# A change to a kernel

A Trainium2 kernel in Tile for eight cores. Each change is traced through the code before it is run; then its result is given, and at the end why.

## The inputs

From the reference program:

~~~python
kernel_name = 'mk_adj_resnorm_d4_adj_512_bc7d25'
~~~

The reference program's inputs, by name, type and shape, before any split over the cores:

~~~text
x: bfloat16 [128, 128, 512]
adj: bfloat16 [128, 128, 128]
L0_gnn_kernel: bfloat16 [512, 512]
L0_gnn_bias: bfloat16 [512]
L1_gnn_W_qk: bfloat16 [128, 512]
L1_gnn_W_v: bfloat16 [512, 512]
L2_gnn_W: bfloat16 [512, 1024]
L3_gnn_W: bfloat16 [512, 512]
L3_gnn_b: bfloat16 [512]
~~~

## The kernel

This version passes the check below.

~~~python
from concourse import bass, mybir
from concourse.libnrt import PhysicalAddress, get_dma_mask_from_physical, logical_to_physical_core_id
from concourse.masks import make_identity
BF = mybir.dt.bfloat16
F32 = mybir.dt.float32
ALU = mybir.AluOpType
ACTF = mybir.ActivationFunctionType
X = mybir.AxisListType.X
NB = 16
G = 2
N = 128
D = 512
C = D // 128
def input_shard_spec():
    every = ("core_a", "core_b", "hbm")
    return {"x": (every, None, None), "adj": (every, None, None)}
def kernel(tc, ins, outs):
    nc = tc.nc
    x, adj = ins["x"], ins["adj"]
    out = outs[0]
    groups = NB // G
    import contextlib
    with contextlib.ExitStack() as ctx:
        const = ctx.enter_context(tc.tile_pool(name="const", bufs=1))
        big = ctx.enter_context(tc.tile_pool(name="big", bufs=1))
        raw = ctx.enter_context(tc.tile_pool(name="raw", bufs=1))
        work = ctx.enter_context(tc.tile_pool(name="work", bufs=2))
        psum = ctx.enter_context(tc.psum_pool(name="psum", bufs=2))
        ident = const.tile([128, 128], BF, name="ident")
        make_identity(nc, ident[:])
        identf = const.tile([128, 128], F32, name="identf")
        nc.vector.tensor_copy(identf[:], ident[:])
        nhalf = const.tile([128, G], F32, name="nhalf")
        nc.vector.memset(nhalf[:], -0.5)
        onescol = const.tile([128, 1], BF, name="onescol")
        nc.vector.memset(onescol[:], 1.0)
        sel0 = const.tile([128, 128], BF, name="sel0")
        nc.vector.memset(sel0[:], 0.0)
        nc.vector.memset(sel0[0:1, :], 1.0)
        b0 = const.tile([128, D], BF, name="b0")
        nc.vector.memset(b0[:], 0.0)
        adj_t = [big.tile([128, G, 128], BF, name=f"adj{g}") for g in range(groups)]
        x_t = [big.tile([128, G, D], BF, name=f"x{g}") for g in range(groups)]
        k0 = const.tile([128, C, D], BF, name="k0")
        w3 = const.tile([128, C, D], BF, name="w3")
        wv_raw = raw.tile([128, C, D], BF, name="wv_raw")
        w2_raw = raw.tile([128, C, 2 * D], BF, name="w2_raw")
        wqk_raw = raw.tile([128, D], BF, name="wqk_raw")
        b3 = const.tile([128, D], BF, name="b3")
        def load_adj(g, eng):
            eng.dma_start(out=adj_t[g][:], in_=adj[g * G:(g + 1) * G].rearrange("b n m -> n b m"))
        def load_x(g, eng):
            eng.dma_start(out=x_t[g][:], in_=x[g * G:(g + 1) * G].rearrange("b n f -> n b f"))
        load_adj(0, nc.sync)
        nc.scalar.dma_start(out=wqk_raw[:], in_=ins["L1_gnn_W_qk"][:, :])
        load_x(0, nc.sync)
        nc.scalar.dma_start(out=wv_raw[:], in_=ins["L1_gnn_W_v"].rearrange("(c p) d -> p c d", p=128))
        nc.sync.dma_start(out=k0[:], in_=ins["L0_gnn_kernel"].rearrange("(c p) o -> p c o", p=128))
        nc.scalar.dma_start(out=b0[0:1, :], in_=ins["L0_gnn_bias"][:].unsqueeze(0))
        load_adj(1, nc.scalar)
        load_x(1, nc.sync)
        nc.sync.dma_start(out=w2_raw[:], in_=ins["L2_gnn_W"].rearrange("(c p) d -> p c d", p=128))
        load_adj(2, nc.sync)
        load_x(2, nc.sync)
        nc.sync.dma_start(out=b3[:], in_=ins["L3_gnn_b"][:].unsqueeze(0).broadcast_to([128, D]))
        nc.sync.dma_start(out=w3[:], in_=ins["L3_gnn_W"].rearrange("(c p) o -> p c o", p=128))
        for g in range(3, groups):
            load_adj(g, nc.sync)
            load_x(g, nc.sync)
        wvT = const.tile([128, C, D], BF, name="wvT")
        wqkT = const.tile([128, C, 128], BF, name="wqkT")
        w2T = const.tile([128, 2 * C, D], BF, name="w2T")
        flip = [0]
        def evac(dst, src):
            flip[0] ^= 1
            if flip[0]:
                nc.vector.tensor_copy(dst, src)
            else:
                nc.scalar.copy(dst, src)
        def weight_T(dst, src_of):
            p = psum.tile([128, C, 128], BF, tag="tp", name="wt_ps")
            for j in range(C):
                nc.tensor.transpose(p[:, j, :], src_of(j), ident[:])
            evac(dst, p[:])
        def weights_l1():
            weight_T(wqkT[:], lambda j: wqk_raw[:, j * 128:(j + 1) * 128])
            for c in range(C):
                weight_T(wvT[:, c, :].rearrange("p (j e) -> p j e", j=C),
                         lambda j: wv_raw[:, j, c * 128:(c + 1) * 128])
        def weights_l2():
            for c in range(2 * C):
                weight_T(w2T[:, c, :].rearrange("p (j e) -> p j e", j=C),
                         lambda j: w2_raw[:, j, c * 128:(c + 1) * 128])
        anT = [big.tile([128, G, 128], BF, name=f"anT{g}") for g in range(groups)]
        ajT = [big.tile([128, G, 128], BF, name=f"ajT{g}") for g in range(groups)]
        degc = [big.tile([128, G], F32, name=f"degc{g}") for g in range(groups)]
        rs = [big.tile([128, G], F32, name=f"rs{g}") for g in range(groups)]
        def bc(ap):
            return ap.unsqueeze(2).broadcast_to([128, G, 128])
        def rsqrt(dst, src, scale, bias):
            n = src.shape[1]
            t = work.tile([128, G], F32, tag="lg", bufs=4, name="lg")
            nc.gpsimd.tensor_scalar(t[:, 0:n], src, scale, bias, ALU.mult, ALU.add)
            nc.gpsimd.tensor_tensor(dst, t[:, 0:n], nhalf[:, 0:n], ALU.pow)
        pre = {}
        def prep(g):
            a = adj_t[g]
            eng = nc.vector if g == 0 else nc.gpsimd
            deg = work.tile([128, G], F32, name="deg")
            nc.vector.tensor_reduce(out=deg[:], in_=a[:], axis=X, op=ALU.add)
            dh = work.tile([128, G], F32, name="dh")
            rsqrt(dh[:], deg[:], 1.0, 1.0)
            dg = work.tile([128, G], F32, name="dg")
            nc.vector.tensor_scalar(dg[:], deg[:], 1e-6, None, ALU.max)
            nc.vector.tensor_scalar(degc[g][:], dg[:], 0.125, None, ALU.mult)
            rdeg = work.tile([128, G], F32, name="rdeg")
            nc.vector.reciprocal(rdeg[:], dg[:])
            ah = work.tile([128, G, 128], BF, name="ah")
            eng.tensor_tensor(ah[:], a[:], ident[:].unsqueeze(1).broadcast_to([128, G, 128]), ALU.add)
            ahd = work.tile([128, G, 128], BF, name="ahd")
            eng.tensor_tensor(ahd[:], ah[:], bc(dh[:]), ALU.mult)
            ajn = work.tile([128, G, 128], BF, name="ajn")
            eng.tensor_tensor(ajn[:], a[:], bc(rdeg[:]), ALU.mult)
            pre[g] = ahd, ajn, dh
        def prep_an(g):
            ahd, _, dh = pre[g]
            p = psum.tile([128, G, 128], BF, tag="tp", name="an_ps")
            for j in range(G):
                nc.tensor.transpose(p[:, j, :], ahd[:, j, :], ident[:])
            nc.vector.tensor_tensor(anT[g][:], p[:], bc(dh[:]), ALU.mult)
        def prep_aj(g):
            _, ajn, _ = pre[g]
            p2 = psum.tile([128, G, 128], BF, tag="tp", name="aj_ps")
            for j in range(G):
                nc.tensor.transpose(p2[:, j, :], ajn[:, j, :], ident[:])
            nc.scalar.copy(ajT[g][:], p2[:])
        def prep_rs(g):
            p3 = psum.tile([128, G], F32, tag="sm", name="rs_ps")
            for j in range(G):
                nc.tensor.matmul(p3[:, j:j + 1], lhsT=anT[g][:, j, :], rhs=onescol[:], start=True, stop=True)
            nc.vector.tensor_copy(rs[g][:], p3[:])
        class LN:
            def __init__(self, name):
                self.h = work.tile([128, G, D], BF, tag="h", bufs=6, name="h")
                self.sum = work.tile([128, G], F32, tag="sum", bufs=7, name="sum")
                self.nm = work.tile([128, G], F32, tag="nm", bufs=7, name="nm")
                self.ssq = work.tile([128, G], F32, tag="ssq", bufs=7, name="ssq")
                self.rstd = work.tile([128, G], F32, tag="rstd", bufs=7, name="rstd")
            def residual(self, j, in0, scalar, op0, in1):
                nc.vector.scalar_tensor_tensor(self.h[:, j, :], in0, scalar, in1, op0, ALU.add,
                                               accum_out=self.sum[:, j:j + 1])
            def finish(self, dst_of, per=G, after=None):
                for k in range(0, G, per):
                    sl = slice(k, k + per)
                    nc.vector.tensor_scalar(self.nm[:, sl], self.sum[:, sl], -1.0 / D, None, ALU.mult)
                    for j in range(k, k + per):
                        junk = work.tile([128, D], BF, tag="junk", bufs=2, name="junk")
                        nc.scalar.activation(junk[:], self.h[:, j, :], ACTF.Square, bias=self.nm[:, j:j + 1],
                                             accum_out=self.ssq[:, j:j + 1])
                    rsqrt(self.rstd[:, sl], self.ssq[:, sl], 1.0 / D, 1e-5)
                    for j in range(k, k + per):
                        nc.vector.tensor_scalar(dst_of(j), self.h[:, j, :], self.nm[:, j:j + 1],
                                                self.rstd[:, j:j + 1], ALU.add, ALU.mult)
                    if after is not None:
                        after(k, per)
        cur = {g: x_t[g] for g in range(groups)}
        def new_x():
            return work.tile([128, G, D], BF, tag="xn", bufs=9, name="xn")
        def agg_T(xj, aT, on_act):
            p = psum.tile([128, C, 128], F32, tag="ag", name="ag_ps")
            for c in range(C):
                nc.tensor.matmul(p[:, c, :], lhsT=xj[:, c * 128:(c + 1) * 128], rhs=aT, start=True, stop=True)
            s = work.tile([128, C, 128], BF, tag="agT", bufs=3, name="agT")
            (nc.scalar.copy if on_act else nc.vector.tensor_copy)(s[:], p[:])
            return s
        def x_T(xj, tag, bufs):
            p = psum.tile([128, C, 128], BF, tag="tp", name="xT_ps")
            for c in range(C):
                nc.tensor.transpose(p[:, c, :], xj[:, c * 128:(c + 1) * 128], ident[:])
            s = work.tile([128, C, 128], BF, tag=tag, bufs=bufs, name="xT")
            nc.vector.tensor_copy(s[:], p[:])
            return s
        lns, lhs, xT1, qks, wgs, wsm, ens = {}, {}, {}, {}, {}, {}, {}
        def norm(key, g):
            xn = new_x()
            lns.pop((key, g)).finish(lambda j: xn[:, j, :])
            cur[g] = xn
        def l0a(g, j):
            lhs[0, g, j] = agg_T(cur[g][:, j, :], anT[g][:, j, :], True)
        def l0b(g, j):
            if j == 0:
                lns[0, g] = LN("l0")
            a = lhs.pop((0, g, j))
            p = psum.tile([128, D], F32, tag="po", name="po")
            for c in range(C):
                nc.tensor.matmul(p[:], lhsT=a[:, c, :], rhs=k0[:, c, :], start=(c == 0), stop=False)
            nc.tensor.matmul(p[:], lhsT=sel0[:], rhs=b0[:], start=False, stop=True)
            lns[0, g].residual(j, p[:], 0.0, ALU.max, cur[g][:, j, :])
            if j == G - 1:
                norm(0, g)
        def l1t(g, j):
            xT1[g, j] = x_T(cur[g][:, j, :], "xT1", 5)
        def l1q(g, j):
            t = xT1[g, j]
            p = psum.tile([128, 128], F32, tag="sm", name="qk_ps")
            for c in range(C):
                nc.tensor.matmul(p[:], lhsT=t[:, c, :], rhs=wqkT[:, c, :], start=(c == 0), stop=(c == C - 1))
            qk = work.tile([128, 128], BF, tag="qk", bufs=4, name="qk")
            nc.scalar.copy(qk[:], p[:])
            qks[g, j] = qk
        def l1k(g, j):
            if j == 0:
                wgs[g] = work.tile([128, G], F32, tag="wg", bufs=2, name="wg")
            qk = qks.pop((g, j))
            p2 = psum.tile([128, 64], F32, tag="sm", name="ak_ps")
            nc.tensor.matmul(p2[:], lhsT=ajT[g][:, j, :], rhs=qk[:, 64:128], start=True, stop=True)
            jk = work.tile([128, 64], F32, tag="jk", bufs=2, name="jk")
            nc.vector.scalar_tensor_tensor(jk[:], p2[:], degc[g][:, j:j + 1], qk[:, 0:64], ALU.mult, ALU.mult,
                                           accum_out=wgs[g][:, j:j + 1])
        def l1s(g):
            pT = psum.tile([G, 128], F32, tag="sm", name="pT")
            nc.tensor.matmul(pT[:], lhsT=wgs[g][:], rhs=identf[:], start=True, stop=True)
            nmx = work.tile([G, 1], F32, tag="nmx", name="nmx")
            nc.vector.tensor_reduce(out=nmx[:], in_=pT[:], axis=X, op=ALU.max, negate=True)
            e = work.tile([G, 128], F32, tag="e", name="e")
            es = work.tile([G, 1], F32, tag="es", name="es")
            nc.scalar.activation(e[:], pT[:], ACTF.Exp, bias=nmx[:], accum_out=es[:])
            er = work.tile([G, 1], F32, tag="er", name="er")
            nc.vector.reciprocal(er[:], es[:])
            en = work.tile([G, 128], F32, tag="en", name="en")
            nc.vector.tensor_scalar(en[:], e[:], er[:], None, ALU.mult)
            ens[g] = en
        def l1w(g):
            pw = psum.tile([128, G], F32, tag="sm", name="pw")
            nc.tensor.matmul(pw[:], lhsT=ens.pop(g)[:], rhs=identf[0:G, 0:G], start=True, stop=True)
            w = work.tile([128, G], F32, tag="wsm", bufs=3, name="wsm")
            nc.vector.tensor_copy(w[:], pw[:])
            wsm[g] = w
        def l1v(g, j):
            if j == 0:
                lns[1, g] = LN("l1")
            t = xT1.pop((g, j))
            p = psum.tile([128, D], F32, tag="po", name="po")
            for c in range(C):
                nc.tensor.matmul(p[:], lhsT=t[:, c, :], rhs=wvT[:, c, :], start=(c == 0), stop=(c == C - 1))
            lns[1, g].residual(j, p[:], wsm[g][:, j:j + 1], ALU.mult, cur[g][:, j, :])
            if j == G - 1:
                norm(1, g)
        def l2a(g, j):
            xj = cur[g][:, j, :]
            lhs[2, g, j] = x_T(xj, "xT2", 3), agg_T(xj, ajT[g][:, j, :], True)
        def l2b(g, j):
            if j == 0:
                lns[2, g] = LN("l2")
            t, a = lhs.pop((2, g, j))
            p = psum.tile([128, D], F32, tag="po", name="po")
            for c in range(C):
                nc.tensor.matmul(p[:], lhsT=t[:, c, :], rhs=w2T[:, c, :], start=(c == 0), stop=False)
            for c in range(C):
                nc.tensor.matmul(p[:], lhsT=a[:, c, :], rhs=w2T[:, C + c, :], start=False, stop=(c == C - 1))
            lns[2, g].residual(j, p[:], 0.0, ALU.max, cur[g][:, j, :])
            if j == G - 1:
                norm(2, g)
        def l3a(g, j):
            xj = cur[g][:, j, :]
            rb = work.tile([128, D], BF, tag="rb", bufs=2, name="rb")
            nc.gpsimd.tensor_scalar(rb[:], b3[:], rs[g][:, j:j + 1], 0.0, ALU.mult, ALU.add)
            xb = work.tile([128, D], BF, tag="xb", bufs=2, name="xb")
            nc.gpsimd.tensor_tensor(xb[:], rb[:], xj, ALU.add)
            lhs[3, g, j] = agg_T(xj, anT[g][:, j, :], True), xb
        def l3b(g, j):
            if j == 0:
                lns[3, g] = LN("l3")
            a, xb = lhs.pop((3, g, j))
            p = psum.tile([128, D], F32, tag="po", name="po")
            for c in range(C):
                nc.tensor.matmul(p[:], lhsT=a[:, c, :], rhs=w3[:, c, :], start=(c == 0), stop=(c == C - 1))
            lns[3, g].residual(j, p[:], 1.0, ALU.mult, xb[:])
            if j == G - 1:
                y = yout[g]
                lns.pop((3, g)).finish(lambda j: y[:, j, :], per=1 if g == groups - 1 else G,
                                       after=lambda k, per: ship(g, k, per))
        yout = x_t
        dram = ctx.enter_context(tc.tile_pool(name="dram", bufs=1, space=bass.MemoryType.DRAM))
        in_dram = 4
        land = [dram.tile([7, G, N, D], BF, name=f"land{g}") if g < in_dram else
                big.tile([128, 7, G, D], BF, name=f"land{g}") for g in range(groups)]
        cc = ctx.enter_context(tc.collective(replica_groups=[list(range(8))],
                                             shared_outs=[t[:] for t in land], sems=groups + 1))
        def phys_of(logical, pa):
            return logical_to_physical_core_id(logical % 128, pa.node_id, trn_type="TRN2")
        def ship(g, k, per):
            recv = cc.sems[g + (k > 0)]
            sl = slice(k, k + per)
            b0_ = g * G + k
            for arm in tc.SwitchCoreId([mybir.EngineType.Pool, mybir.EngineType.SP], n=512):
                rank = arm.logical % 8
                root = arm.logical - rank
                pa = arm.pa
                tgt = phys_of(root, pa)
                if rank:
                    dst = (land[g][rank - 1, sl].rearrange("b n f -> n b f") if g < in_dram
                           else land[g][:, rank - 1, sl])
                    cc.remote_dma(dst, yout[g][:, sl], remote_sem=recv, pid=tgt % 8, routing_id=pa.rid,
                                  dma_engine_mask=get_dma_mask_from_physical(pa.phys, tgt))
                else:
                    cc.wait_entry_barrier(synchronizes=[land[g][:]])
                    nc.sync.dma_start(out=out[b0_:b0_ + per].rearrange("b n f -> n b f"), in_=yout[g][:, sl])
                    total = sum(bin(get_dma_mask_from_physical(phys_of(root + r, pa), pa.phys)).count("1")
                                for r in range(1, 8))
                    got = land[g][:, sl] if g < in_dram else land[g][:, :, sl]
                    cc.wait_inc(recv, total, acquire=[got])
                    for r in range(1, 8):
                        b = r * NB + b0_
                        if g < in_dram:
                            nc.sync.dma_start(out=out[b:b + per], in_=land[g][r - 1, sl])
                        else:
                            nc.sync.dma_start(out=out[b:b + per].rearrange("b n f -> n b f"),
                                              in_=land[g][:, r - 1, sl])
        heavy = []
        ok = lambda g: 0 <= g < groups
        for t in range(groups + 3):
            a, b, c, d = t, t - 1, t - 2, t - 3
            lead = []
            if ok(b):
                lead = [[(l1t, b, 0), (l1t, b, 1)], [(l1q, b, 0), (l1q, b, 1)], [(l1k, b, 0), (l1k, b, 1)], [(l1s, b)]]
            slot = []
            if ok(a):
                slot += [((l0b, a, j), (l0a, a, j)) for j in range(G)]
            if ok(c):
                slot += [((l2b, c, j), (l2a, c, j)) for j in range(G)]
            nv = len(slot)
            if ok(b):
                slot += [((l1v, b, j), None) for j in range(G)]
            if ok(d):
                slot += [((l3b, d, j), (l3a, d, j)) for j in range(G)]
            now = [[] for _ in slot]
            for i, items in enumerate(lead):
                now[min(i, nv)] += items
            if ok(b):
                now[nv] += [(l1w, b)]
            if ok(t + 1):
                now[-1] += [(prep_an, t + 1), (prep_aj, t + 1), (prep_rs, t + 1)]
            if t == 1:
                now[1] += [(weights_l2,)]
            heavy += [(h, l, n) for (h, l), n in zip(slot, now)]
        def run(item):
            item[0](*item[1:])
        with tc.manual_schedule(engines={mybir.EngineType.PE}):
            prep(0)
            weights_l1()
            prep_an(0)
            prep_aj(0)
            prep_rs(0)
            prep(1)
            run(heavy[0][1])
            for i, (h, _, now) in enumerate(heavy):
                if h[0] is l0b and h[2] == 0 and ok(h[1] + 2):
                    prep(h[1] + 2)
                for item in now:
                    run(item)
                if i + 1 < len(heavy) and heavy[i + 1][1] is not None:
                    run(heavy[i + 1][1])
                run(h)
~~~

## The check

Each version is built for the chip and then run in the instruction-level simulator with its race detector on. The run must end, and the outputs must be finite and agree with the reference within bounds. A version can fail by a data race, a semaphore race, a deadlock, NaN or inf, wrong values, a read of memory that it has not written, or a refusal by the build. The simulator fills memory that was never written with NaN and refuses most reads of bytes that still belong to an earlier tile. Tile gives a tile its slot at its first write; tiles of one tag take their slots in the order in which the code first writes them, while other ready work may be reordered; a deadlock over slots is found when the kernel is built.

## Change 1, to the kernel above

~~~diff
--- before.py
+++ after.py
@@ -38,7 +38,6 @@
         nc.vector.memset(sel0[:], 0.0)
         nc.vector.memset(sel0[0:1, :], 1.0)
         b0 = const.tile([128, D], BF, name="b0")
-        nc.vector.memset(b0[:], 0.0)
         adj_t = [big.tile([128, G, 128], BF, name=f"adj{g}") for g in range(groups)]
         x_t = [big.tile([128, G, D], BF, name=f"x{g}") for g in range(groups)]
         k0 = const.tile([128, C, D], BF, name="k0")
@@ -52,19 +51,21 @@
         def load_x(g, eng):
             eng.dma_start(out=x_t[g][:], in_=x[g * G:(g + 1) * G].rearrange("b n f -> n b f"))
         load_adj(0, nc.sync)
-        nc.scalar.dma_start(out=wqk_raw[:], in_=ins["L1_gnn_W_qk"][:, :])
-        load_x(0, nc.sync)
-        nc.scalar.dma_start(out=wv_raw[:], in_=ins["L1_gnn_W_v"].rearrange("(c p) d -> p c d", p=128))
+        load_x(0, nc.scalar)
         nc.sync.dma_start(out=k0[:], in_=ins["L0_gnn_kernel"].rearrange("(c p) o -> p c o", p=128))
-        nc.scalar.dma_start(out=b0[0:1, :], in_=ins["L0_gnn_bias"][:].unsqueeze(0))
-        load_adj(1, nc.scalar)
+        nc.scalar.dma_start(out=b0[:], in_=ins["L0_gnn_bias"][:].unsqueeze(0).broadcast_to([128, D]))
+        load_adj(1, nc.sync)
+        nc.sync.dma_start(out=wqk_raw[:], in_=ins["L1_gnn_W_qk"][:, :])
         load_x(1, nc.sync)
-        nc.sync.dma_start(out=w2_raw[:], in_=ins["L2_gnn_W"].rearrange("(c p) d -> p c d", p=128))
+        nc.sync.dma_start(out=wv_raw[:], in_=ins["L1_gnn_W_v"].rearrange("(c p) d -> p c d", p=128))
         load_adj(2, nc.sync)
         load_x(2, nc.sync)
+        nc.sync.dma_start(out=w2_raw[:], in_=ins["L2_gnn_W"].rearrange("(c p) d -> p c d", p=128))
+        load_adj(3, nc.sync)
+        load_x(3, nc.sync)
         nc.sync.dma_start(out=b3[:], in_=ins["L3_gnn_b"][:].unsqueeze(0).broadcast_to([128, D]))
         nc.sync.dma_start(out=w3[:], in_=ins["L3_gnn_W"].rearrange("(c p) o -> p c o", p=128))
-        for g in range(3, groups):
+        for g in range(4, groups):
             load_adj(g, nc.sync)
             load_x(g, nc.sync)
         wvT = const.tile([128, C, D], BF, name="wvT")
@@ -82,15 +83,14 @@
             for j in range(C):
                 nc.tensor.transpose(p[:, j, :], src_of(j), ident[:])
             evac(dst, p[:])
-        def weights_l1():
+        def t_wqk():
             weight_T(wqkT[:], lambda j: wqk_raw[:, j * 128:(j + 1) * 128])
-            for c in range(C):
-                weight_T(wvT[:, c, :].rearrange("p (j e) -> p j e", j=C),
-                         lambda j: wv_raw[:, j, c * 128:(c + 1) * 128])
-        def weights_l2():
-            for c in range(2 * C):
-                weight_T(w2T[:, c, :].rearrange("p (j e) -> p j e", j=C),
-                         lambda j: w2_raw[:, j, c * 128:(c + 1) * 128])
+        def t_wv(c):
+            weight_T(wvT[:, c, :].rearrange("p (j e) -> p j e", j=C),
+                     lambda j: wv_raw[:, j, c * 128:(c + 1) * 128])
+        def t_w2(c):
+            weight_T(w2T[:, c, :].rearrange("p (j e) -> p j e", j=C),
+                     lambda j: w2_raw[:, j, c * 128:(c + 1) * 128])
         anT = [big.tile([128, G, 128], BF, name=f"anT{g}") for g in range(groups)]
         ajT = [big.tile([128, G, 128], BF, name=f"ajT{g}") for g in range(groups)]
         degc = [big.tile([128, G], F32, name=f"degc{g}") for g in range(groups)]
@@ -106,20 +106,20 @@
         def prep(g):
             a = adj_t[g]
             eng = nc.vector if g == 0 else nc.gpsimd
-            deg = work.tile([128, G], F32, name="deg")
+            deg = work.tile([128, G], F32, name="deg", bufs=4)
             nc.vector.tensor_reduce(out=deg[:], in_=a[:], axis=X, op=ALU.add)
-            dh = work.tile([128, G], F32, name="dh")
+            dh = work.tile([128, G], F32, name="dh", bufs=4)
             rsqrt(dh[:], deg[:], 1.0, 1.0)
-            dg = work.tile([128, G], F32, name="dg")
+            dg = work.tile([128, G], F32, name="dg", bufs=4)
             nc.vector.tensor_scalar(dg[:], deg[:], 1e-6, None, ALU.max)
             nc.vector.tensor_scalar(degc[g][:], dg[:], 0.125, None, ALU.mult)
-            rdeg = work.tile([128, G], F32, name="rdeg")
+            rdeg = work.tile([128, G], F32, name="rdeg", bufs=4)
             nc.vector.reciprocal(rdeg[:], dg[:])
             ah = work.tile([128, G, 128], BF, name="ah")
             eng.tensor_tensor(ah[:], a[:], ident[:].unsqueeze(1).broadcast_to([128, G, 128]), ALU.add)
-            ahd = work.tile([128, G, 128], BF, name="ahd")
+            ahd = work.tile([128, G, 128], BF, name="ahd", bufs=4)
             eng.tensor_tensor(ahd[:], ah[:], bc(dh[:]), ALU.mult)
-            ajn = work.tile([128, G, 128], BF, name="ajn")
+            ajn = work.tile([128, G, 128], BF, name="ajn", bufs=4)
             eng.tensor_tensor(ajn[:], a[:], bc(rdeg[:]), ALU.mult)
             pre[g] = ahd, ajn, dh
         def prep_an(g):
@@ -135,7 +135,7 @@
                 nc.tensor.transpose(p2[:, j, :], ajn[:, j, :], ident[:])
             nc.scalar.copy(ajT[g][:], p2[:])
         def prep_rs(g):
-            p3 = psum.tile([128, G], F32, tag="sm", name="rs_ps")
+            p3 = psum.tile([128, G], F32, tag="sm", bufs=1, name="rs_ps")
             for j in range(G):
                 nc.tensor.matmul(p3[:, j:j + 1], lhsT=anT[g][:, j, :], rhs=onescol[:], start=True, stop=True)
             nc.vector.tensor_copy(rs[g][:], p3[:])
@@ -149,23 +149,20 @@
             def residual(self, j, in0, scalar, op0, in1):
                 nc.vector.scalar_tensor_tensor(self.h[:, j, :], in0, scalar, in1, op0, ALU.add,
                                                accum_out=self.sum[:, j:j + 1])
-            def finish(self, dst_of, per=G, after=None):
-                for k in range(0, G, per):
-                    sl = slice(k, k + per)
-                    nc.vector.tensor_scalar(self.nm[:, sl], self.sum[:, sl], -1.0 / D, None, ALU.mult)
-                    for j in range(k, k + per):
-                        junk = work.tile([128, D], BF, tag="junk", bufs=2, name="junk")
-                        nc.scalar.activation(junk[:], self.h[:, j, :], ACTF.Square, bias=self.nm[:, j:j + 1],
-                                             accum_out=self.ssq[:, j:j + 1])
-                    rsqrt(self.rstd[:, sl], self.ssq[:, sl], 1.0 / D, 1e-5)
-                    for j in range(k, k + per):
-                        nc.vector.tensor_scalar(dst_of(j), self.h[:, j, :], self.nm[:, j:j + 1],
-                                                self.rstd[:, j:j + 1], ALU.add, ALU.mult)
-                    if after is not None:
-                        after(k, per)
+            def finish(self, dst_of, k, per):
+                sl = slice(k, k + per)
+                nc.vector.tensor_scalar(self.nm[:, sl], self.sum[:, sl], -1.0 / D, None, ALU.mult)
+                for j in range(k, k + per):
+                    junk = work.tile([128, D], BF, tag="junk", bufs=2, name="junk")
+                    nc.scalar.activation(junk[:], self.h[:, j, :], ACTF.Square, bias=self.nm[:, j:j + 1],
+                                         accum_out=self.ssq[:, j:j + 1])
+                rsqrt(self.rstd[:, sl], self.ssq[:, sl], 1.0 / D, 1e-5)
+                for j in range(k, k + per):
+                    nc.vector.tensor_scalar(dst_of(j), self.h[:, j, :], self.nm[:, j:j + 1],
+                                            self.rstd[:, j:j + 1], ALU.add, ALU.mult)
         cur = {g: x_t[g] for g in range(groups)}
         def new_x():
-            return work.tile([128, G, D], BF, tag="xn", bufs=9, name="xn")
+            return work.tile([128, G, D], BF, tag="xn", bufs=11, name="xn")
         def agg_T(xj, aT, on_act):
             p = psum.tile([128, C, 128], F32, tag="ag", name="ag_ps")
             for c in range(C):
@@ -180,45 +177,55 @@
             s = work.tile([128, C, 128], BF, tag=tag, bufs=bufs, name="xT")
             nc.vector.tensor_copy(s[:], p[:])
             return s
-        lns, lhs, xT1, qks, wgs, wsm, ens = {}, {}, {}, {}, {}, {}, {}
-        def norm(key, g):
-            xn = new_x()
-            lns.pop((key, g)).finish(lambda j: xn[:, j, :])
-            cur[g] = xn
+        lns, lhs, xT1, qks, wgs, wsm, ens, nxt = {}, {}, {}, {}, {}, {}, {}, {}
+        def norm(key, g, j):
+            per = per_of(g)
+            if j == 0:
+                nxt[g] = new_x()
+            if (j + 1) % per == 0:
+                xn = nxt[g]
+                lns[key, g].finish(lambda i: xn[:, i, :], j + 1 - per, per)
+            if j == G - 1:
+                cur[g] = nxt[g]
+        def per_of(g):
+            return 1 if g >= groups - 2 else G
+        def now_x(g, j):
+            return cur[g][:, j, :]
         def l0a(g, j):
             lhs[0, g, j] = agg_T(cur[g][:, j, :], anT[g][:, j, :], True)
         def l0b(g, j):
             if j == 0:
                 lns[0, g] = LN("l0")
             a = lhs.pop((0, g, j))
-            p = psum.tile([128, D], F32, tag="po", name="po")
+            p = psum.tile([128, D], F32, tag="po", bufs=3, name="po")
             for c in range(C):
                 nc.tensor.matmul(p[:], lhsT=a[:, c, :], rhs=k0[:, c, :], start=(c == 0), stop=False)
             nc.tensor.matmul(p[:], lhsT=sel0[:], rhs=b0[:], start=False, stop=True)
             lns[0, g].residual(j, p[:], 0.0, ALU.max, cur[g][:, j, :])
-            if j == G - 1:
-                norm(0, g)
+            norm(0, g, j)
         def l1t(g, j):
-            xT1[g, j] = x_T(cur[g][:, j, :], "xT1", 5)
-        def l1q(g, j):
-            t = xT1[g, j]
-            p = psum.tile([128, 128], F32, tag="sm", name="qk_ps")
-            for c in range(C):
-                nc.tensor.matmul(p[:], lhsT=t[:, c, :], rhs=wqkT[:, c, :], start=(c == 0), stop=(c == C - 1))
-            qk = work.tile([128, 128], BF, tag="qk", bufs=4, name="qk")
+            xT1[g, j] = x_T(cur[g][:, j, :], "xT1", 6)
+        def l1q(g):
+            p = psum.tile([128, G, 128], F32, tag="sm", bufs=1, name="qk_ps")
+            for j in range(G):
+                for c in range(C):
+                    nc.tensor.matmul(p[:, j, :], lhsT=xT1[g, j][:, c, :], rhs=wqkT[:, c, :],
+                                     start=(c == 0), stop=(c == C - 1))
+            qk = work.tile([128, G, 128], BF, tag="qk", bufs=3, name="qk")
             nc.scalar.copy(qk[:], p[:])
-            qks[g, j] = qk
-        def l1k(g, j):
-            if j == 0:
-                wgs[g] = work.tile([128, G], F32, tag="wg", bufs=2, name="wg")
-            qk = qks.pop((g, j))
-            p2 = psum.tile([128, 64], F32, tag="sm", name="ak_ps")
-            nc.tensor.matmul(p2[:], lhsT=ajT[g][:, j, :], rhs=qk[:, 64:128], start=True, stop=True)
-            jk = work.tile([128, 64], F32, tag="jk", bufs=2, name="jk")
-            nc.vector.scalar_tensor_tensor(jk[:], p2[:], degc[g][:, j:j + 1], qk[:, 0:64], ALU.mult, ALU.mult,
-                                           accum_out=wgs[g][:, j:j + 1])
+            qks[g] = qk
+        def l1k(g):
+            wgs[g] = work.tile([128, G], F32, tag="wg", bufs=2, name="wg")
+            qk = qks.pop(g)
+            p2 = psum.tile([128, G, 64], F32, tag="sm", bufs=1, name="ak_ps")
+            for j in range(G):
+                nc.tensor.matmul(p2[:, j, :], lhsT=ajT[g][:, j, :], rhs=qk[:, j, 64:128], start=True, stop=True)
+            for j in range(G):
+                jk = work.tile([128, 64], F32, tag="jk", bufs=2, name="jk")
+                nc.vector.scalar_tensor_tensor(jk[:], p2[:, j, :], degc[g][:, j:j + 1], qk[:, j, 0:64], ALU.mult,
+                                               ALU.mult, accum_out=wgs[g][:, j:j + 1])
         def l1s(g):
-            pT = psum.tile([G, 128], F32, tag="sm", name="pT")
+            pT = psum.tile([G, 128], F32, tag="sm", bufs=1, name="pT")
             nc.tensor.matmul(pT[:], lhsT=wgs[g][:], rhs=identf[:], start=True, stop=True)
             nmx = work.tile([G, 1], F32, tag="nmx", name="nmx")
             nc.vector.tensor_reduce(out=nmx[:], in_=pT[:], axis=X, op=ALU.max, negate=True)
@@ -231,7 +238,7 @@
             nc.vector.tensor_scalar(en[:], e[:], er[:], None, ALU.mult)
             ens[g] = en
         def l1w(g):
-            pw = psum.tile([128, G], F32, tag="sm", name="pw")
+            pw = psum.tile([128, G], F32, tag="sm", bufs=1, name="pw")
             nc.tensor.matmul(pw[:], lhsT=ens.pop(g)[:], rhs=identf[0:G, 0:G], start=True, stop=True)
             w = work.tile([128, G], F32, tag="wsm", bufs=3, name="wsm")
             nc.vector.tensor_copy(w[:], pw[:])
@@ -240,12 +247,11 @@
             if j == 0:
                 lns[1, g] = LN("l1")
             t = xT1.pop((g, j))
-            p = psum.tile([128, D], F32, tag="po", name="po")
+            p = psum.tile([128, D], F32, tag="po", bufs=3, name="po")
             for c in range(C):
                 nc.tensor.matmul(p[:], lhsT=t[:, c, :], rhs=wvT[:, c, :], start=(c == 0), stop=(c == C - 1))
             lns[1, g].residual(j, p[:], wsm[g][:, j:j + 1], ALU.mult, cur[g][:, j, :])
-            if j == G - 1:
-                norm(1, g)
+            norm(1, g, j)
         def l2a(g, j):
             xj = cur[g][:, j, :]
             lhs[2, g, j] = x_T(xj, "xT2", 3), agg_T(xj, ajT[g][:, j, :], True)
@@ -253,18 +259,17 @@
             if j == 0:
                 lns[2, g] = LN("l2")
             t, a = lhs.pop((2, g, j))
-            p = psum.tile([128, D], F32, tag="po", name="po")
+            p = psum.tile([128, D], F32, tag="po", bufs=3, name="po")
             for c in range(C):
                 nc.tensor.matmul(p[:], lhsT=t[:, c, :], rhs=w2T[:, c, :], start=(c == 0), stop=False)
             for c in range(C):
                 nc.tensor.matmul(p[:], lhsT=a[:, c, :], rhs=w2T[:, C + c, :], start=False, stop=(c == C - 1))
             lns[2, g].residual(j, p[:], 0.0, ALU.max, cur[g][:, j, :])
-            if j == G - 1:
-                norm(2, g)
+            norm(2, g, j)
         def l3a(g, j):
             xj = cur[g][:, j, :]
             rb = work.tile([128, D], BF, tag="rb", bufs=2, name="rb")
-            nc.gpsimd.tensor_scalar(rb[:], b3[:], rs[g][:, j:j + 1], 0.0, ALU.mult, ALU.add)
+            nc.scalar.activation(rb[:], b3[:], ACTF.Copy, scale=rs[g][:, j:j + 1])
             xb = work.tile([128, D], BF, tag="xb", bufs=2, name="xb")
             nc.gpsimd.tensor_tensor(xb[:], rb[:], xj, ALU.add)
             lhs[3, g, j] = agg_T(xj, anT[g][:, j, :], True), xb
@@ -272,25 +277,28 @@
             if j == 0:
                 lns[3, g] = LN("l3")
             a, xb = lhs.pop((3, g, j))
-            p = psum.tile([128, D], F32, tag="po", name="po")
+            p = psum.tile([128, D], F32, tag="po", bufs=3, name="po")
             for c in range(C):
                 nc.tensor.matmul(p[:], lhsT=a[:, c, :], rhs=w3[:, c, :], start=(c == 0), stop=(c == C - 1))
             lns[3, g].residual(j, p[:], 1.0, ALU.mult, xb[:])
-            if j == G - 1:
+            per = per_of(g)
+            if (j + 1) % per == 0:
                 y = yout[g]
-                lns.pop((3, g)).finish(lambda j: y[:, j, :], per=1 if g == groups - 1 else G,
-                                       after=lambda k, per: ship(g, k, per))
+                lns[3, g].finish(lambda i: y[:, i, :], j + 1 - per, per)
+                ship(g, j + 1 - per, per)
         yout = x_t
         dram = ctx.enter_context(tc.tile_pool(name="dram", bufs=1, space=bass.MemoryType.DRAM))
+        units = [(g, k) for g in range(groups) for k in range(0, G, per_of(g))]
         in_dram = 4
-        land = [dram.tile([7, G, N, D], BF, name=f"land{g}") if g < in_dram else
-                big.tile([128, 7, G, D], BF, name=f"land{g}") for g in range(groups)]
+        land = [dram.tile([7, per_of(g), N, D], BF, name=f"land{g}_{k}") if u < in_dram else
+                big.tile([128, 7, per_of(g), D], BF, name=f"land{g}_{k}") for u, (g, k) in enumerate(units)]
         cc = ctx.enter_context(tc.collective(replica_groups=[list(range(8))],
-                                             shared_outs=[t[:] for t in land], sems=groups + 1))
+                                             shared_outs=[t[:] for t in land], sems=len(units)))
         def phys_of(logical, pa):
             return logical_to_physical_core_id(logical % 128, pa.node_id, trn_type="TRN2")
         def ship(g, k, per):
-            recv = cc.sems[g + (k > 0)]
+            u = units.index((g, k))
+            recv = cc.sems[u]
             sl = slice(k, k + per)
             b0_ = g * G + k
             for arm in tc.SwitchCoreId([mybir.EngineType.Pool, mybir.EngineType.SP], n=512):
@@ -299,66 +307,61 @@
                 pa = arm.pa
                 tgt = phys_of(root, pa)
                 if rank:
-                    dst = (land[g][rank - 1, sl].rearrange("b n f -> n b f") if g < in_dram
-                           else land[g][:, rank - 1, sl])
+                    dst = land[u][rank - 1].rearrange("b n f -> n b f") if u < in_dram else land[u][:, rank - 1]
                     cc.remote_dma(dst, yout[g][:, sl], remote_sem=recv, pid=tgt % 8, routing_id=pa.rid,
                                   dma_engine_mask=get_dma_mask_from_physical(pa.phys, tgt))
                 else:
-                    cc.wait_entry_barrier(synchronizes=[land[g][:]])
+                    cc.wait_entry_barrier(synchronizes=[land[u][:]])
                     nc.sync.dma_start(out=out[b0_:b0_ + per].rearrange("b n f -> n b f"), in_=yout[g][:, sl])
                     total = sum(bin(get_dma_mask_from_physical(phys_of(root + r, pa), pa.phys)).count("1")
                                 for r in range(1, 8))
-                    got = land[g][:, sl] if g < in_dram else land[g][:, :, sl]
-                    cc.wait_inc(recv, total, acquire=[got])
-                    for r in range(1, 8):
-                        b = r * NB + b0_
-                        if g < in_dram:
-                            nc.sync.dma_start(out=out[b:b + per], in_=land[g][r - 1, sl])
-                        else:
-                            nc.sync.dma_start(out=out[b:b + per].rearrange("b n f -> n b f"),
-                                              in_=land[g][:, r - 1, sl])
-        heavy = []
-        ok = lambda g: 0 <= g < groups
-        for t in range(groups + 3):
-            a, b, c, d = t, t - 1, t - 2, t - 3
-            lead = []
-            if ok(b):
-                lead = [[(l1t, b, 0), (l1t, b, 1)], [(l1q, b, 0), (l1q, b, 1)], [(l1k, b, 0), (l1k, b, 1)], [(l1s, b)]]
-            slot = []
-            if ok(a):
-                slot += [((l0b, a, j), (l0a, a, j)) for j in range(G)]
-            if ok(c):
-                slot += [((l2b, c, j), (l2a, c, j)) for j in range(G)]
-            nv = len(slot)
-            if ok(b):
-                slot += [((l1v, b, j), None) for j in range(G)]
-            if ok(d):
-                slot += [((l3b, d, j), (l3a, d, j)) for j in range(G)]
-            now = [[] for _ in slot]
-            for i, items in enumerate(lead):
-                now[min(i, nv)] += items
-            if ok(b):
-                now[nv] += [(l1w, b)]
-            if ok(t + 1):
-                now[-1] += [(prep_an, t + 1), (prep_aj, t + 1), (prep_rs, t + 1)]
-            if t == 1:
-                now[1] += [(weights_l2,)]
-            heavy += [(h, l, n) for (h, l), n in zip(slot, now)]
+                    cc.wait_inc(recv, total, acquire=[land[u][:]])
+                    rest = out.rearrange("(r q) n f -> r q n f", q=NB)[1:8, b0_:b0_ + per]
+                    if u < in_dram:
+                        nc.sync.dma_start(out=rest, in_=land[u][:])
+                    else:
+                        for i in range(per):
+                            nc.sync.dma_start(out=rest[:, i].rearrange("r n f -> n r f"), in_=land[u][:, :, i])
+        L0, V, L2, L3 = (l0a, l0b), (None, l1v), (l2a, l2b), (l3a, l3b)
+        order = [(L0, 0), (L0, 1), (L0, 2), (L0, 3), (V, 0), (L0, 4), (V, 1), (L2, 0),
+                 (L0, 5), (L2, 1), (V, 2), (L3, 0), (L0, 6), (L2, 2), (V, 3), (L3, 1),
+                 (L0, 7), (L2, 3), (V, 4), (L3, 2), (V, 5), (L2, 4), (L3, 3), (V, 6), (L2, 5), (L3, 4),
+                 (V, 7), (L2, 6), (L3, 5)]
+        heavy = [(kind, g, j) for kind, g in order for j in range(G)]
+        heavy += [(L3, 6, 0), (L2, 7, 0), (L2, 7, 1), (L3, 6, 1), (L3, 7, 0), (L3, 7, 1)]
+        light = [[] for _ in heavy]
+        def first(kind, g):
+            return heavy.index((kind, g, 0))
+        for g in range(groups):
+            v = first(V, g)
+            for back, items in ((5, [(l1t, g, 0), (l1t, g, 1)]), (4, [(l1q, g)]),
+                                (3, [(l1k, g)]), (2, [(l1s, g)]), (0, [(l1w, g)])):
+                light[v - back] += items
+            if g:
+                a = first(L0, g)
+                light[max(a - 2, 0)] += [(prep_an, g)]
+                light[a] += [(prep_aj, g)]
+                light[a + 1] += [(prep_rs, g)]
+        for g in range(groups - 1, 0, -1):
+            light[max(first(L0, g) - 5, 0)].insert(0, (prep, g))
+        for c in range(C):
+            light[c] += [(t_wv, c)]
+        light[0] += [(t_wqk,)]
+        for c in range(2 * C):
+            light[C + c] += [(t_w2, c)]
         def run(item):
             item[0](*item[1:])
         with tc.manual_schedule(engines={mybir.EngineType.PE}):
             prep(0)
-            weights_l1()
             prep_an(0)
+            l0a(0, 0)
             prep_aj(0)
             prep_rs(0)
-            prep(1)
-            run(heavy[0][1])
-            for i, (h, _, now) in enumerate(heavy):
-                if h[0] is l0b and h[2] == 0 and ok(h[1] + 2):
-                    prep(h[1] + 2)
-                for item in now:
+            for i, ((_, b), g, j) in enumerate(heavy):
+                for item in light[i]:
                     run(item)
-                if i + 1 < len(heavy) and heavy[i + 1][1] is not None:
-                    run(heavy[i + 1][1])
-                run(h)
+                if i + 1 < len(heavy):
+                    (a, _), g1, j1 = heavy[i + 1]
+                    if a is not None:
+                        a(g1, j1)
+                b(g, j)
~~~

### Trace

1. Hunks in order.
   - `b0`: the memset is dropped and a 128-row broadcast load added. Loads move between queues.
   - Weight transposes become `t_wqk`, `t_wv(c)`, `t_w2(c)`.
   - `prep`: small tiles, `ahd` and `ajn` go to `bufs=4`.
   - Tag `sm` goes to 1 slot, `po` to 3, `xn` to 11, `xT1` to 6.
   - `finish(dst_of, k, per)` handles one chunk. `norm` runs per j and uses `nxt`; groups 6 and 7 get `per=1`.
   - `l1q`/`l1k` handle both j in one PSUM tile.
   - `l3a` computes `rb` on ScalarE.
   - `land` and the semaphores are indexed by unit.
   - Remote rows are stored by merged DMAs.
   - The slot loop is replaced by `order`, `heavy` and `light`.

2. `b0`. Who writes partitions 1 to 127 without the memset? `broadcast_to([128, D])` into `b0[:]` fills all rows. `sel0` is 1 only in row 0, so `lhsT=sel0, rhs=b0` adds the bias exactly once. It closes.

3. PSUM space. `tp` 2 (1 KiB tiles), `ag` 2 (512 fp32), `po` 3, `sm` 1 make 8 banks, which is all of them. Every `sm` call says `bufs=1` and every `po` call `bufs=3`, so the counts agree.

4. SBUF space.
   - `const` is about 24.1 KiB and `raw` 13 KiB.
   - `big` is about 84.5 KiB. It includes `land`: two tiles of 14336 B and four of 7168 B, 57344 B, as before.
   - `work` is about 63 KiB: `xn` 22528, `h` 12288, `xT1` 6144, the rest smaller.
   - The total is near 185 KiB against about 208, so space is no concern.

5. Heavy indices. Each entry of `order` takes two places.
   - L0 g starts at 0, 2, 4, 6, 10, 16, 24, 32.
   - V g starts at 8, 12, 20, 28, 36, 40, 46, 52.
   - L2 0 to 6 start at 14, 18, 26, 34, 42, 48, 54.
   - L3 0 to 5 start at 22, 30, 38, 44, 50, 56.
   - The tail: 58 L3(6,0), 59 and 60 L2(7), 61 L3(6,1), 62 and 63 L3(7).

6. Does any stage read `cur[g]` before its predecessor sets it?
   - `l1t` runs at V-5: 3, 7, 15, 23, 31, 35, 41, 47. L0 g ends at 1, 3, 5, 7, 11, 17, 25, 33, always earlier.
   - `l2a` for L2 0 runs at step 13, and V 0 ends at 9. For L2 5 it is 47 against 41, for L2 6 it is 53 against 47, and for L2 7 it is 58 against 53.
   - `l3a(6,0)` runs at 57, and L2 6 ends at 55. `l3a(7,0)` runs at 61 before `b`, and L2(7,1) sets `cur[7]` at 60.
   - With `per=1`, `cur[g] = nxt[g]` still waits for j=1, so the j=1 residual reads the old x. All hold.

7. Are prepared operands traced before use?
   - `prep` for 1 to 7 lands at 0, 0, 1, 5, 11, 19, 27. The descending `insert(0, ...)` puts prep(1), prep(2) ahead of `prep_an(1)` in `light[0]`.
   - `prep_an` lands at L0-2, and `l0a(g,0)` is called at L0-1, after its light items: for g=1, 0 then 1; for g=7, 30 then 31.
   - `prep_aj(1)` at 2 precedes `l1k(1)` at 9. `prep_rs(g)` precedes every `l3a`.
   - `t_wqk` at 0 precedes `l1q(0)` at 4, `t_wv` at 0..3 precedes 8, and `t_w2` at 4..11 precedes 14.
   - `l0a(0,0)` is called before the loop, after `prep_an(0)`. No operand comes late.

8. Could a slot chain deadlock?
   - `xn`: at most six groups lie between L0 and L3, plus replaced tiles awaiting a last reader; 11 slots cover this.
   - `xT1`: V 4 and V 5 overlap at 35..37 with four tiles, under 6.
   - `agT` and `xT2` look ahead one step, with three slots.
   - `ahd`/`ajn`: the fifth allocation, prep(4) at step 5, reuses group 0's slot, whose transposes precede the loop.
   - `sm` with one slot: each tile is drained by VectorE or ScalarE from inputs already produced. `pw` needs `en`, which derives from the already released `pT`; at step 36 `l1w(4)` precedes `l1q(5)`. PE order equals the first-write order.
   - `h` has six slots, each released after `finish`. No cycle appears.

9. Two j in one bank. `qk_ps` finishes its four matmuls for j=0 before j=1 starts. A `start` clears bits over the bank, not data, by the Trainium skill's PSUM page, so the complete j=0 sums survive. In `l1k`, could VectorE read `p2[:, 0, :]` while PE writes `p2[:, 1, :]`? The addresses are disjoint but the bank is shared, and that page calls simultaneous access an error. Both matmuls precede both reads in code, and Tile serializes same-bank pairs of two engines within a tensor, so the read waits for the second matmul.

10. `finish` per chunk. For group 6, j=0: the residual writes `sum[:, 0:1]`, then `nm`, `ssq` and `rstd` touch column 0 and `xn[:, 0, :]` is written. j=1 does column 1. For `per=2`, `(j+1) % 2 == 0` holds at j=1 with k=0. All columns are written before being read.

11. `l3a`. `activation(rb, b3, ACTF.Copy, scale=rs[...])` takes a `[128,1]` fp32 scale. The Trainium skill's ScalarE page allows per-partition pointer scales, and the immediate bias is zero. The result equals the former `b3*rs + 0`. The Copy function has special operand handling, so a small doubt about the builder remains. The Pool add orders after `rb` through Tile.

12. Units. `units` is six (g,0) entries plus (6,0), (6,1), (7,0), (7,1): ten, with ten semaphores, one per unit. Each receives only seven senders' increments, and `total` sums the same masks. Units 0 to 3 have per=2 in DRAM. For unit 9, `land[9][:, rank-1]` is [128,1,512], matching `yout[7][:, 1:2]`.

13. Root stores. `rest` for u<4 is [7,2,128,512], equal to `land[u]`; its rows are r*16+b0_, the same as before. For u>=4, `rest[:, i]` rearranged is [128,7,512], matching `land[u][:, :, i]`, with partitions in dim 0. `acquire` covers the whole tile. `yout[6]` slice 0 ships while slice 1 is written: disjoint bytes. Senders do not wait on the root's stores, so the root's SP wait closes no loop.

14. No fault has emerged. The riskiest new access is the VectorE read of one half of `ak_ps` beside the matmul of the other half, closed by both matmuls being coded ahead of the reads under same-bank serialization. Next come the single `sm` slot and the Copy scale operand. The forecast is a pass.

Verdict before the run: it passes the check (chance of passing: 83 in 100).

### Result

The version passed the check.

## Why change 1 passed

A near version deadlocked:

~~~text
concourse.bass_interp.DeadlockException: Deadlock detected!
Tile po_404 (needed by I-405, InstActivation from kernel.py::193) is waiting for a slot of tag 'po' (without tag= or offset=, a tile's tag is its name) of pool 'psum' (bufs=3); all of that tag's slots are held by po_239, po_323, po_349.
Tile dh_292 (needed by I-295, InstTensorTensor from kernel.py::101) is waiting for a slot of tag 'dh' (without tag= or offset=, a tile's tag is its name) of pool 'work' (bufs=2); all of that tag's slots are held by dh_258, dh_275.
[cut]
~~~

From that version to this one (the hunks that bear on the fault; 3 others are left out):

~~~diff
--- before.py
+++ after.py
@@ -104,18 +107,18 @@
             a = adj_t[g]
             eng = nc.vector if g == 0 else nc.gpsimd
-            deg = work.tile([128, G], F32, name="deg")
+            deg = work.tile([128, G], F32, name="deg", bufs=4)
             nc.vector.tensor_reduce(out=deg[:], in_=a[:], axis=X, op=ALU.add)
-            dh = work.tile([128, G], F32, name="dh")
+            dh = work.tile([128, G], F32, name="dh", bufs=4)
             rsqrt(dh[:], deg[:], 1.0, 1.0)
-            dg = work.tile([128, G], F32, name="dg")
+            dg = work.tile([128, G], F32, name="dg", bufs=4)
             nc.vector.tensor_scalar(dg[:], deg[:], 1e-6, None, ALU.max)
             nc.vector.tensor_scalar(degc[g][:], dg[:], 0.125, None, ALU.mult)
-            rdeg = work.tile([128, G], F32, name="rdeg")
+            rdeg = work.tile([128, G], F32, name="rdeg", bufs=4)
             nc.vector.reciprocal(rdeg[:], dg[:])
             ah = work.tile([128, G, 128], BF, name="ah")
             eng.tensor_tensor(ah[:], a[:], ident[:].unsqueeze(1).broadcast_to([128, G, 128]), ALU.add)
-            ahd = work.tile([128, G, 128], BF, name="ahd")
+            ahd = work.tile([128, G, 128], BF, name="ahd", bufs=4)
             eng.tensor_tensor(ahd[:], ah[:], bc(dh[:]), ALU.mult)
-            ajn = work.tile([128, G, 128], BF, name="ajn")
+            ajn = work.tile([128, G, 128], BF, name="ajn", bufs=4)
             eng.tensor_tensor(ajn[:], a[:], bc(rdeg[:]), ALU.mult)
             pre[g] = ahd, ajn, dh
@@ -336,5 +343,6 @@
                 light[a] += [(prep_aj, g)]
                 light[a + 1] += [(prep_rs, g)]
-                light[max(a - 8, 0)].insert(0, (prep, g))
+        for g in range(groups - 1, 0, -1):
+            light[max(first(L0, g) - 5, 0)].insert(0, (prep, g))
         for c in range(C):
             light[c] += [(t_wv, c)]
~~~

The riskiest place is the placement of `prep` against PE's fixed order. `prep_an(g)` needs that group's `dh` and `ahd`, and their slots free only after PE's transposes.

In the near version, `light[max(a - 8, 0)].insert(0, (prep, g))` ran with g rising. Groups 1, 2 and 3 (a = 2, 4, 6) all landed in `light[0]`, reversed: prep(3), prep(2), prep(1), then `prep_an(1)`. With `dh` at two slots, dh_258 and dh_275 are likely groups 3 and 2, and dh_292, still waiting, group 1. `prep_an(1)` cannot start without it, and the readers that free the other two, `prep_an(2)` and `prep_an(3)`, come later on PE. `l0b(0, 0)` is stuck behind it too, so po_239, po_323 and po_349 stay held: the `po` line is likely a consequence.

This version inserts with g falling, so prep(1) leads, in `max(first(L0, g) - 5, 0)` (0, 0, 1, 5, ...), and gives `dh`, `ahd` and `ajn` four slots. Prep(4) at step 5 is the first to reuse a slot, that of group 0, whose transposes precede the loop. Which of the two edits alone would suffice is not run.

The rule comes from the stated slot behaviour, the message and `tc.manual_schedule(engines={mybir.EngineType.PE})`: a slot frees after its tile's last reader, and PE runs in code order.

On a chip. No chip run of this version is shown, and a pass in the simulator leaves that open.

The trace in hindsight. The forecast was right. Step 7 decided it: the descending `insert(0, ...)` puts prep(1) and prep(2) ahead of `prep_an(1)`. Step 8 supplied the other half, four `ahd`/`ajn` slots with prep(4) reusing group 0's; it did not name `dh`, the tag in the message, which has the same count and whose last reader is the VectorE multiply that follows the transposes of `prep_an`. The recounts hold: starts 0 to 32 for L0, prep at 0, 0, 1, 5, 11, 19, 27, ten units, eight PSUM banks. The pass settles step 11's doubt about `ACTF.Copy` with a pointer scale for the build and simulator.

To carry over. When a change prefetches a preparation stage ahead of a fixed PE order, write out the order in which several `insert(0, ...)` calls leave one list, and count the live tiles of each tag against its slots until their PE readers run.
